# A change to a kernel

A Trainium2 kernel in raw Bass. Each change is traced through the code before it is run; then its result is given, and at the end why.

## The inputs

From the reference program:

~~~python
kernel_name = 'mk_adaln_ffn_d2_seqx_r8_5cb313'
~~~

The reference program's inputs, by name, type and shape:

~~~text
x: float32 [8, 128, 512]
itok_B_2_6: int32 [8]
condB_coeff: float32 [8]
mask_Bx4096x4096_ik1: int32 [8, 512, 512]
L0_cond_W_gate: float32 [1376, 512]
L0_cond_W_up: float32 [1376, 512]
L0_cond_W_down: float32 [512, 1376]
L0_cond_A_gate: float32 [1, 16, 16, 512]
L0_cond_B_gate: float32 [1, 16, 1376, 16]
L0_cond_A_up: float32 [1, 16, 16, 512]
L0_cond_B_up: float32 [1, 16, 1376, 16]
L0_cond_A_down: float32 [1, 16, 16, 1376]
L0_cond_B_down: float32 [1, 16, 512, 16]
L0_ffn_lora_A: float32 [8, 16, 512]
L0_ffn_lora_B: float32 [8, 512, 16]
L0_ffn_W: float32 [512, 512]
L0_ffn_bias: float32 [512]
L0_ffn_lora_weights: float32 [8]
L1_cond_W: float32 [512, 512]
L1_cond_b: float32 [512]
L1_ffn_A: float32 [64, 16, 512]
L1_ffn_B: float32 [64, 512, 16]
L1_ffn_Wr: float32 [64, 512]
~~~

## The kernel

This version passes the check below. Parts that the changes do not touch are left out, as marked.

~~~python
from contextlib import ExitStack
import numpy as np
import concourse.bass as bass
from concourse import mybir
F32 = mybir.dt.float32
F32R = mybir.dt.float32r
I32 = mybir.dt.int32
ALU = mybir.AluOpType
ACT = mybir.ActivationFunctionType
AX_X = mybir.AxisListType.X
P = 128
BATCH, SEQ, D = 8, 128, 512
T = BATCH * SEQ
KD = D // P
HALF = T // 2
PAIR = 2 * SEQ
NPAIR = BATCH // 2
F = 1376
FT = -(-F // P)
FPAD = FT * P
RANK = 16
ADAPTERS = 16
LORA_SCALE = 0.5
FFN_SCALE = 2.0
MOE_SCALE = 2.0
EXPERTS = 64
TOPK = 16
JT = EXPERTS * RANK // P
PREP = 5
DVE_SPLITS = 4
WC_RAW = 4
W0_AFTER = ((0, 1), (2,), (3,), ())
NEG = -3.0e38
WARM_UP = 10
AD_LOADS_AFTER = 3
AD_SPLITS_AFTER = (5, 6, 7, 8)
KB = 1024
AM_SLOTS = 4
H_ORDER = [(j + dj, s) for j in range(0, JT, AM_SLOTS) for s in range(2) for dj in range(AM_SLOTS)]
HALF_TAIL = len(H_ORDER) - AM_SLOTS
def build(nc, x_t, itok, itok_rows, row_base, coeff, mask_w, w_gu, w_dn, a_gu, a_dn, b_gu, b_dn,
          lora_a, lora_b, lora_w, w0_t, bias0, w1_t, bias1, wr_t, a_moe, b_moe, consts, out):
    with ExitStack() as ctx:
        base = -(-nc.sbuf_base // 32) * 32
        def sem(name):
            return ctx.enter_context(nc.semaphore(name))
        def at(name, shape, dtype, offset):
            return nc.alloc_sbuf_tensor_at(name, shape, dtype, offset=base + offset)
        R_CONST = 0
        R_X = R_CONST + 11 * KB // 4
        R_U = R_X + 32 * KB
        R_T = R_U + 40 * KB
        R_S = R_T + 8 * KB
        R_AD = R_S + 4 * KB
        R_ACT = R_AD + 32 * KB
        assert base + R_ACT + 88 * KB <= nc.sbuf_usable_end
        const_sb = at("const_sb", [P, 448], F32, R_CONST)
        block_mask = const_sb[:, 0:PAIR]
        ident = const_sb[:, PAIR:PAIR + P]
        ident2 = const_sb[:, PAIR + P:PAIR + P + EXPERTS]
        small = R_CONST + 448 * 4
        bias0_sb = at("bias0_sb", [P, KD], F32, small)
# ... lines 63 to 74 left out
        def slots(name, shape, dtype, offset):
            return [at(f"{name}{u}", shape, dtype, R_U + 20 * KB * u + offset) for u in range(2)]
# ... lines 77 to 80 left out
        b_st = slots("b_st", [P, NPAIR, 2, P], F32R, 16 * KB)
        t_st = at("t_st", [P, NPAIR, 2, PAIR], F32R, R_T)
        glu = at("glu", [P, 2, HALF], F32, R_S)
        act = at("act", [P, FT * 2 * T], F32R, R_ACT)
        st = R_ACT + 40 * KB
        x_raw = at("x_raw", [P, KD, T], F32, st)
        a_raw = at("a_raw", [P, BATCH, KD, 2, RANK], F32, st + 16 * KB)
        a_st = at("a_st", [P, KD * NPAIR, 2, 2, 32], F32R, st + 20 * KB)
        t_raw = at("t_raw", [P, NPAIR, PAIR], F32, st + 28 * KB)
        warm = at("warm", [P, P + 1], F32, st + 32 * KB)
        ad_st = at("ad_st", [P, FT * NPAIR, 4, 32], F32R, R_AD)
# ... lines 92 to 95 left out
        bd_st = at("bd_st", [P, NPAIR, D], F32R, R_X + 24 * KB)
        td_st = at("td_st", [P, NPAIR, PAIR], F32R, R_T)
        td_raw = at("td_raw", [P, NPAIR, PAIR], F32, R_S)
        d_hl = at("d_hl", [P, 2, KD, T], F32R, R_U)
        la_hl = at("la_hl", [P, 2, D], F32R, R_U + 20 * KB)
# ... lines 101 to 104 left out
        w0_hl = at("w0_hl", [P, 2, KD, D], F32R, R_X)
        x2 = at("x2", [P, KD, T], F32, R_ACT + 56 * KB)
        w1_raw = at("w1_raw", [P, KD, D], F32, R_AD + 16 * KB)
        wc_raw = [at(f"wc_raw{n}", [P, KD, D], F32, place) for n, place in enumerate(
# ... lines 109 to 116 left out
        wr_st = at("wr_st", [P, KD, 2, EXPERTS], F32R, R_ACT + 50 * KB)
        s_sb = at("s_sb", [P, HALF], F32, R_ACT + 52 * KB)
        score = at("score", [P, 4, EXPERTS], F32, R_AD + 12 * KB)
        left1 = at("left1", [P, 4, EXPERTS], F32, R_AD + 13 * KB)
        left2 = at("left2", [P, 4, EXPERTS], F32, R_AD + 14 * KB)
        expo = at("expo", [P, 4, EXPERTS], F32, R_AD + 15 * KB)
        gate2 = at("gate2", [P, 4, 2, EXPERTS], F32, R_ACT + 54 * KB)
        gate_x = at("gate_x", [P, 2, HALF], F32, R_AD)
        am_raw = at("am_raw", [P, 2, KD, P], F32, R_AD + 4 * KB)
        am_hl = at("am_hl", [P, AM_SLOTS, 2, KD, P], F32R, R_X)
        hg_raw = at("hg_raw", [P, 2, HALF], F32, R_AD + 8 * KB)
        hg = [at(f"hg{n}", [P, 2, 2, T], F32R, place) for n, place in enumerate(
            (R_X + 16 * KB, R_ACT, R_ACT + 16 * KB, R_ACT + 32 * KB))]
        bm_raw = at("bm_raw", [P, 2, JT, P], F32, R_U + 32 * KB)
        bm_hl = at("bm_hl", [P, 2, 2, JT, P], F32R, R_AD + 16 * KB)
        ps = ctx.enter_context(nc.psum_tensor("ps", [P, 8, 512], F32))
        dma_itok, dma_const, dma_small = sem("dma_itok"), sem("dma_const"), sem("dma_small")
        dma_w_first = [[sem(f"dma_w_first{u}_{k}") for k in range(KD)] for u in range(2)]
        dma_rows, row_step = sem("dma_rows"), sem("row_step")
        warm_set = sem("warm_set")
        dma_x0 = [sem(f"dma_x0_{k}") for k in range(KD)]
        dma_x1 = [sem(f"dma_x1_{k}") for k in range(KD)]
        dma_w = [sem(f"dma_w{u}") for u in range(2)]
        dma_b = [sem(f"dma_b{u}") for u in range(2)]
        dma_a, dma_ad = sem("dma_a"), sem("dma_ad")
        dma_wd = [sem(f"dma_wd{u}") for u in range(2)]
        dma_bd, dma_lora, dma_ffn_w = sem("dma_bd"), sem("dma_lora"), sem("dma_ffn_w")
        dma_x2 = [sem(f"dma_x2_{s}") for s in range(2)]
        dma_mask = [sem(f"dma_mask{u}") for u in range(WC_RAW)]
        dma_cond_w, dma_l1 = sem("dma_cond_w"), sem("dma_l1")
        dma_am = [sem(f"dma_am{u}") for u in range(2)]
        dma_bm = [sem(f"dma_bm{u}") for u in range(2)]
        dma_out = sem("dma_out")
        x_hi, x_lo = sem("x_hi"), sem("x_lo")
        w_hi, w_lo, b_hi, b_lo = sem("w_hi"), sem("w_lo"), sem("b_hi"), sem("b_lo")
        a_hi, a_lo = sem("a_hi"), sem("a_lo")
        t_ready, t_masked, t_hi, t_lo = sem("t_ready"), sem("t_masked"), sem("t_hi"), sem("t_lo")
        gate_ready, up_ready = sem("gate_ready"), sem("up_ready")
        silu_done, glu_done, act_hi, act_lo = sem("silu_done"), sem("glu_done"), sem("act_hi"), sem("act_lo")
        ad_hi, ad_lo = sem("ad_hi"), sem("ad_lo")
        td_ready, td_masked, td_hi, td_lo = sem("td_ready"), sem("td_masked"), sem("td_hi"), sem("td_lo")
        wd_hi, wd_lo, bd_hi, bd_lo = sem("wd_hi"), sem("wd_lo"), sem("bd_hi"), sem("bd_lo")
        down_tiles, d_ready, d_hi, d_lo = sem("down_tiles"), sem("d_ready"), sem("d_hi"), sem("d_lo")
        lb_scaled, lora_hi, lora_lo = sem("lb_scaled"), sem("lora_hi"), sem("lora_lo")
        w0_ready, w0_sum, w0_hi, w0_lo = sem("w0_ready"), sem("w0_sum"), sem("w0_hi"), sem("w0_lo")
        x2_ready, x2_done = sem("x2_ready"), sem("x2_done")
        coeff_done, wc_formed, wc_added = sem("coeff_done"), sem("wc_formed"), sem("wc_added")
        wc_hi, xs_hi, xs_lo = sem("wc_hi"), sem("xs_hi"), sem("xs_lo")
        wc_lo, wc_lo_late = sem("wc_lo"), sem("wc_lo_late")
        c_ready, c_done, ct_ready, ct_hi, ct_lo = sem("c_ready"), sem("c_done"), sem("ct_ready"), sem("ct_hi"), sem("ct_lo")
        wr_hi, wr_lo = sem("wr_hi"), sem("wr_lo")
        s_ready, s_copied, score_ready = sem("s_ready"), sem("s_copied"), sem("score_ready")
        top_step, shifted, exp_done, gate_done = sem("top_step"), sem("shifted"), sem("exp_done"), sem("gate_done")
        gate_tr, late_banks_free = sem("gate_tr"), sem("late_banks_free")
        am_hi, am_lo, h_ready, hg_mul, hg_hi, hg_lo = (sem("am_hi"), sem("am_lo"), sem("h_ready"), sem("hg_mul"),
                                                      sem("hg_hi"), sem("hg_lo"))
        bm_hi, bm_lo, o_ready = sem("bm_hi"), sem("bm_lo"), sem("o_ready")
        def ranks(b):
            return slice(RANK * (b % 2), RANK * (b % 2) + RANK)
        def a_part(stack, m, h, par):
            return stack[:].rearrange("q (k p) m h r -> q k p m h r", p=NPAIR)[:, :, :, m, h, ranks(par)]
        def a_own(m, par):
            return a_raw[:].rearrange("q (p two) k m r -> q k p two m r", two=2)[:, :, :, par, m]
        block = ctx.enter_context(nc.Block())
        @block.sync
        def _(sp):
            for k in range(KD):
                sp.dma_start(x_raw[:, k, 0:HALF], x_t[:, k, 0:HALF]).then_inc(dma_x0[k], 16)
            for k in range(KD):
                sp.dma_start(w_raw[1][:, :, k], w_gu[1, :, :, k]).then_inc(dma_w_first[1][k], 16)
            for k in range(KD):
                sp.dma_start(x_raw[:, k, HALF:T], x_t[:, k, HALF:T]).then_inc(dma_x1[k], 16)
            sp.wait_ge(dma_itok, 16)
            for b in range(BATCH):
# ... lines 191 to 197 left out
            def load_tile(f, slot):
                for made in (w_hi, w_lo):
                    sp.wait_ge(made, 2 * KD + f - 3)
                sp.dma_start(w_raw[slot][:], w_gu[bass.ds(f, 1)]).then_inc(dma_w[slot], 16)
            with sp.Fori(0, (FT - 3) // 2) as i:
                for u in range(2):
                    load_tile(2 * i + 2 + u, u)
# ... lines 205 to 212 left out
            def load_wd(f):
                sp.wait_ge(wd_hi, f - 1)
                sp.wait_ge(wd_lo, f - 1)
                sp.dma_start(wd_raw[:, f % 2], w_dn[f]).then_inc(dma_wd[f % 2], 16)
            def load_mask(b):
                if b >= WC_RAW:
                    sp.wait_ge(wc_lo, b - WC_RAW + 1)
                    sp.wait_ge(wc_hi, b - WC_RAW + 1)
                elif b == 3:
                    sp.wait_ge(w0_lo, KD)
                    sp.wait_ge(w0_hi, KD)
                sp.dma_start(wc_raw[b % WC_RAW][:].bitcast(I32), mask_w[b]).then_inc(dma_mask[b % WC_RAW], 16)
# ... lines 225 to 237 left out
                    load_mask(4)
            sp.wait_ge(down_tiles, 7)
            sp.dma_start(bias1_sb[:], bias1.partition_broadcast(P)).then_inc(dma_l1, 16)
            sp.dma_start(wr_raw[:], wr_t).then_inc(dma_l1, 16)
            load_mask(5)
            sp.wait_ge(d_ready, 2 * KD)
            for s in range(2):
                half = slice(s * HALF, s * HALF + HALF)
                sp.dma_start(x2[:, :, half], x_t[:, :, half]).then_inc(dma_x2[s], 16)
            load_mask(6)
            load_mask(7)
            def load_am(j):
                if j >= 2:
                    sp.wait_ge(am_hi, j - 1)
                    sp.wait_ge(am_lo, j - 1)
                sp.dma_start(am_raw[:, j % 2], a_moe[j]).then_inc(dma_am[j % 2], 16)
            sp.wait_ge(wc_hi, 5)
            sp.wait_ge(wc_lo_late, 5 - DVE_SPLITS)
            for j in range(4):
                load_am(j)
            sp.wait_ge(wc_hi, BATCH)
            sp.wait_ge(wc_lo_late, BATCH - DVE_SPLITS)
            for o in range(2):
                sp.dma_start(bm_raw[:, o], b_moe[o]).then_inc(dma_bm[o], 16)
            for j in range(4, JT):
                load_am(j)
            for o in range(2, KD):
                sp.wait_ge(bm_hi, o - 1)
                sp.wait_ge(bm_lo, o - 1)
                sp.dma_start(bm_raw[:, o % 2], b_moe[o]).then_inc(dma_bm[o % 2], 16)
            for n in range(2 * KD):
                o, s = n // 2, n % 2
                sp.wait_ge(late_banks_free, 4 + n + 1)
                half = slice(s * HALF, s * HALF + HALF)
                sp.dma_start(out[o, :, half], x2[:, o, half]).then_inc(dma_out, 16)
            sp.wait_ge(dma_out, 16 * 2 * KD)
        @block.gpsimd
        def _(pool):
            for k in range(2, KD):
                pool.dma_start(w_raw[0][:, :, k], w_gu[0, :, :, k]).then_inc(dma_w_first[0][k], 16)
            pool.dma_start(itok_sb[:], itok).then_inc(dma_itok, 16)
            pool.dma_start(itok_own[:], itok_rows).then_inc(dma_rows, 16)
            pool.dma_start(row_sb[:], row_base).then_inc(dma_rows, 16)
            pool.wait_ge(dma_rows, 32)
            nc.gpsimd.tensor_scalar(itok_first[:], itok_own[:], RANK, None, ALU.mult).then_inc(row_step, 1)
            pool.wait_ge(row_step, 1)
            nc.gpsimd.tensor_tensor(row_of[:], row_sb[:], itok_first[:].unsqueeze(1).broadcast_to([P, FT, NPAIR]),
                                    ALU.add).then_inc(row_step, 1)
            pool.wait_ge(row_step, 2)
            def load_b(f):
                for p in range(NPAIR):
                    nc.gpsimd.indirect_dma_start(
                        b_raw[f % 2][:, p].rearrange("q m f -> q (m f)"), None, b_gu,
                        bass.IndirectOffsetOnAxis(ap=row_of[:, f, p:p + 1], axis=0)).then_inc(dma_b[f % 2], 16)
            def load_ad():
                pool.wait_ge(dma_itok, 16)
                for b in range(BATCH):
                    adapter = pool.value_load(itok_sb[0:1, b:b + 1], min_val=0, max_val=ADAPTERS - 1)
                    pool.dma_start(ad_raw[:, b].rearrange("q f r -> q (f r)"),
                                   a_dn[bass.ds(adapter, 1)]).then_inc(dma_ad, 16)
            def split_ad(b):
                own = ad_st[:].rearrange("q (f p) c r -> q f p c r", p=NPAIR)[:, :, b // 2]
                nc.gpsimd.tensor_copy(own[:, :, 0:3, ranks(b)],
                                      ad_raw[:, b].unsqueeze(2).broadcast_to([P, FT, 3, RANK])).then_inc(ad_hi, 1)
                pool.wait_ge(ad_hi, b + 1)
                nc.gpsimd.tensor_tensor(own[:, :, 3, ranks(b)], ad_raw[:, b],
                                        own[:, :, 0, ranks(b)].bitcast(F32), ALU.subtract).then_inc(ad_lo, 1)
# ... lines 305 to 324 left out
            for b in range(BATCH):
                pool.wait_ge(wc_formed, b + 1)
                wc = wc_raw[b % WC_RAW]
                nc.gpsimd.tensor_tensor(wc[:], wc[:], w1_raw[:], ALU.add).then_inc(wc_added, 1)
            for b in range(DVE_SPLITS, BATCH):
                pool.wait_ge(wc_hi, b + 1)
# ... lines 331 to 333 left out
            def am_low(j):
                pool.wait_ge(am_hi, j + 1)
                nc.gpsimd.tensor_tensor(am_hl[:, j % AM_SLOTS, 1], am_raw[:, j % 2], am_hl[:, j % AM_SLOTS, 0].bitcast(F32),
                                        ALU.subtract).then_inc(am_lo, 1)
            def bm_low(o):
                pool.wait_ge(bm_hi, o + 1)
                nc.gpsimd.tensor_tensor(bm_hl[:, o % 2, 1], bm_raw[:, o % 2], bm_hl[:, o % 2, 0].bitcast(F32),
                                        ALU.subtract).then_inc(bm_lo, 1)
            for j in range(JT):
                am_low(j)
            for o in range(KD):
                bm_low(o)
        @block.scalar
        def _(act_e):
            def copy(out, in_):
                return nc.scalar.activation(out, in_, ACT.Copy)
            def x_high(k, s):
                if s == 0:
                    act_e.wait_ge(dma_x0[k], 16)
                else:
                    act_e.wait_ge(dma_x1[k], 16)
                half = slice(s * HALF, s * HALF + HALF)
                copy(x_hl[:, 0, k, half], x_raw[:, k, half]).then_inc(x_hi, 1)
            def split_w(f, slot, use):
                act_e.wait_ge(dma_w[slot], 16 * (use - 1))
                if not isinstance(f, int) or f >= 2:
                    act_e.wait_ge(up_ready, 2 * f - 2)
                copy(w_hl[slot][:, 0], w_raw[slot][:]).then_inc(w_hi, 1)
            def split_b(f, slot, use):
                act_e.wait_ge(dma_b[slot], 64 * use)
                copy(b_st[slot][:], b_raw[slot][:]).then_inc(b_hi, 1)
            def split(f, slot, use):
                split_w(f, slot, use)
                split_b(f, slot, use)
            def evacuate(f, bank, first=False):
                for s in range(2):
                    act_e.wait_ge(gate_ready, 2 * f + s + 1)
                    if not first:
                        act_e.wait_ge(act_lo, 2 * f + s - 1)
                    nc.scalar.activation(glu[:, s], ps[:, 4 * bank + 2 * s], ACT.Silu).then_inc(silu_done, 1)
                    act_e.wait_ge(glu_done, 2 * f + s + 1)
                    copy(act[:, bass.ds(f * (2 * T) + s * HALF, HALF)], glu[:, s]).then_inc(act_hi, 1)
            for k in range(2):
                act_e.dma_start(w_raw[0][:, :, k], w_gu[0, :, :, k]).then_inc(dma_w_first[0][k], 16)
            act_e.wait_ge(warm_set, 1)
            nc.scalar.activation(warm[:, P:P + 1], warm[:, 0:1], ACT.Silu)
            def w_first_high(u, k):
                act_e.wait_ge(dma_w_first[u][k], 16)
                copy(w_hl[u][:, 0, :, k], w_raw[u][:, :, k]).then_inc(w_hi, 1)
# ... lines 383 to 394 left out
            for g in range(2):
                two = slice(2 * g, 2 * g + 2)
                act_e.wait_ge(t_masked, 2 * g + 2)
                copy(t_st[0:64, two, 0], t_raw[0:64, two]).then_inc(t_hi, 1)
# ... lines 399 to 415 left out
            def wd_high(f):
                act_e.wait_ge(dma_wd[f % 2], 16 * (f // 2 + 1))
                if f < 2:
                    act_e.wait_ge(up_ready, 2 * FT)
                else:
                    act_e.wait_ge(down_tiles, f - 1)
                copy(wd_hl[:, f % 2, 0], wd_raw[:, f % 2]).then_inc(wd_hi, 1)
            def form(b):
                act_e.wait_ge(dma_mask[b % WC_RAW], 16 * (b // WC_RAW + 1))
                act_e.wait_ge(coeff_done, 2)
                wc = wc_raw[b % WC_RAW]
                nc.scalar.activation(wc[:], wc[:].bitcast(I32), ACT.Identity, bias=coeff_neg[:, b:b + 1],
                                     scale=coeff2[:, b:b + 1]).then_inc(wc_formed, 1)
            def wc_high(b):
                act_e.wait_ge(wc_added, b + 1)
                if b < 3:
                    act_e.wait_ge(down_tiles, 2 * b + 2)
                elif b == 3:
                    act_e.wait_ge(d_ready, 2 * KD)
                elif b == 4:
                    act_e.wait_ge(x2_ready, 2 * KD)
                else:
                    act_e.wait_ge(c_ready, b - PREP + 1)
                copy(wc_hl[b % PREP][:, 0], wc_raw[b % WC_RAW][:]).then_inc(wc_hi, 1)
            def xs_high(b):
                act_e.wait_ge(x2_done, KD if b < BATCH // 2 else 2 * KD)
                if b >= 2:
                    act_e.wait_ge(c_ready, b - 1)
                copy(xs_hl[:, b % 2, 0], x2[:, :, b * SEQ:b * SEQ + SEQ]).then_inc(xs_hi, 1)
            def ct_high(b):
                act_e.wait_ge(ct_ready, b + 1)
                copy(c_hl[:, 0, :, b * SEQ:b * SEQ + SEQ],
                     ps[:, 2 + b % 2].rearrange("p (o t) -> p o t", t=SEQ)).then_inc(ct_hi, 1)
            def am_high(j):
                act_e.wait_ge(dma_am[j % 2], 16 * (j // 2 + 1))
                if j < AM_SLOTS:
                    act_e.wait_ge(c_ready, 5)
                else:
                    act_e.wait_ge(h_ready, H_ORDER.index((j - AM_SLOTS, 1)) + 1)
                copy(am_hl[:, j % AM_SLOTS, 0], am_raw[:, j % 2]).then_inc(am_hi, 1)
            def s_copy(s):
                act_e.wait_ge(s_ready, s + 1)
                copy(s_sb[:], ps[:, 4]).then_inc(s_copied, 1)
            def exponent(s):
                act_e.wait_ge(shifted, s + 1)
                nc.scalar.activation(expo[:], expo[:], ACT.Exp).then_inc(exp_done, 1)
            def gate_copy(s):
                act_e.wait_ge(gate_tr, s + 1)
                copy(gate_x[:, s], ps[:, 6]).then_inc(late_banks_free, 2)
            wd_high(0)
            wd_high(1)
# ... lines 467 to 480 left out
            for s in range(2):
                for o in range(KD):
                    act_e.wait_ge(d_ready, KD * s + o + 1)
                    copy(d_hl[:, 0, o, s * HALF:s * HALF + HALF], ps[:, 4 * s + o]).then_inc(d_hi, 1)
            act_e.wait_ge(dma_l1, 32)
            copy(wr_st[:, :, 0], wr_raw[:]).then_inc(wr_hi, 1)
# ... lines 487 to 501 left out
                    am_high(1)
                if b == 5:
                    s_copy(0)
            ct_high(BATCH - 1)
            exponent(0)
            am_high(2)
            am_high(3)
            def hg_high(n):
                j, s = H_ORDER[n]
                act_e.wait_ge(hg_mul, n + 1)
                copy(hg[j // 2][:, j % 2, 0, s * HALF:s * HALF + HALF], hg_raw[:, n % 2]).then_inc(hg_hi, 1)
            def bm_high(o):
                act_e.wait_ge(dma_bm[o % 2], 16 * (o // 2 + 1))
                if o >= 2:
                    act_e.wait_ge(o_ready, 2 * o - 2)
                copy(bm_hl[:, o % 2, 0], bm_raw[:, o % 2]).then_inc(bm_hi, 1)
            s_copy(1)
            gate_copy(0)
            exponent(1)
            for n in range(4):
                hg_high(n)
            gate_copy(1)
            for n in range(4, 2 * JT):
                if 4 <= n < 8:
                    am_high(n)
                hg_high(n)
                if n in (8, 10):
                    bm_high((n - 8) // 2)
            for o in range(2, KD):
                bm_high(o)
        @block.vector
        def _(dve):
            def low(out, whole, high):
                return nc.vector.tensor_tensor(out, whole, high.bitcast(F32), ALU.subtract)
            def x_low(k, s):
                n = KD * s + k
                dve.wait_ge(x_hi, n + 1)
                half = slice(s * HALF, s * HALF + HALF)
                low(x_hl[:, 1, k, half], x_raw[:, k, half], x_hl[:, 0, k, half]).then_inc(x_lo, 1)
            def w_low(f, slot):
                dve.wait_ge(w_hi, 2 * KD + f - 1)
                low(w_hl[slot][:, 1], w_raw[slot][:], w_hl[slot][:, 0]).then_inc(w_lo, 1)
            def b_low(f, slot):
                dve.wait_ge(b_hi, f + 1)
                for m, rows in enumerate((slice(64, 96), slice(0, 32))):
                    low(b_st[slot][rows, :, m], b_raw[slot][rows, :, m], b_st[slot][rows, :, m]).then_inc(b_lo, 1)
            def evacuate(f, bank):
                for s in range(2):
                    dve.wait_ge(silu_done, 2 * f + s + 1)
                    dve.wait_ge(up_ready, 2 * f + s + 1)
                    done = nc.vector.tensor_tensor(glu[:, s], glu[:, s], ps[:, 4 * bank + 2 * s + 1], ALU.mult)
                    done.then_inc(glu_done, 1)
                    dve.wait_ge(act_hi, 2 * f + s + 1)
                    low(act[:, bass.ds(f * (2 * T) + T + s * HALF, HALF)], glu[:, s],
                        act[:, bass.ds(f * (2 * T) + s * HALF, HALF)]).then_inc(act_lo, 1)
            nc.vector.memset(warm[:], 0.0).then_inc(warm_set, 1)
            def w_first_low(u, k):
                dve.wait_ge(w_hi, KD * u + k + 1)
                low(w_hl[u][:, 1, :, k], w_raw[u][:, :, k], w_hl[u][:, 0, :, k]).then_inc(w_lo, 1)
            for k in range(KD):
                x_low(k, 0)
# ... lines 563 to 573 left out
            def t_mask(p):
                dve.wait_ge(t_ready, p + 1)
                nc.vector.tensor_tensor(t_raw[:, p], ps[:, 6 + p % 2, 0:PAIR], block_mask, ALU.mult).then_inc(t_masked, 1)
            def t_low(g):
                two = slice(2 * g, 2 * g + 2)
                dve.wait_ge(t_hi, 4 * g + 2)
                low(t_st[96:128, two, 0], t_raw[0:32, two], t_st[0:32, two, 0]).then_inc(t_lo, 1)
                low(t_st[32:64, two, 1], t_raw[64:96, two], t_st[64:96, two, 1]).then_inc(t_lo, 1)
# ... lines 582 to 589 left out
            evacuate(1, 1)
            with dve.Fori(0, (FT - 3) // 2) as i:
                for u in range(2):
                    w_low(2 * i + 3 + u, 1 - u)
# ... lines 594 to 596 left out
            dve.wait_ge(dma_lora, 32)
            nc.vector.tensor_scalar(lb_raw[:], lb_raw[:], lora_w_sb[:, 0:1], FFN_SCALE, ALU.mult,
                                    ALU.mult).then_inc(lb_scaled, 1)
            dve.wait_ge(lora_hi, 1)
            low(la_hl[:, 1], la_raw[:], la_hl[:, 0]).then_inc(lora_lo, 1)
            dve.wait_ge(lora_hi, 2)
            low(lb_hl[:, 1], lb_raw[:], lb_hl[:, 0]).then_inc(lora_lo, 1)
            nc.vector.tensor_scalar(coeff2[:], coeff_sb[:], 2.0, None, ALU.mult).then_inc(coeff_done, 1)
            nc.vector.tensor_scalar(coeff_neg[:], coeff_sb[:], -1.0, None, ALU.mult).then_inc(coeff_done, 1)
            evacuate(FT - 1, 0)
            def wd_low(f):
                dve.wait_ge(wd_hi, f + 1)
                low(wd_hl[:, f % 2, 1], wd_raw[:, f % 2], wd_hl[:, f % 2, 0]).then_inc(wd_lo, 1)
# ... lines 610 to 613 left out
            for p in range(NPAIR):
                dve.wait_ge(td_ready, p + 1)
                nc.vector.tensor_tensor(td_raw[:, p], ps[:, 4 + p, 0:PAIR], block_mask, ALU.mult).then_inc(td_masked, 1)
                for k in W0_AFTER[p]:
                    dve.wait_ge(w0_ready, k + 1)
                    nc.vector.tensor_tensor(w0_raw[:, k], w0_raw[:, k], ps[:, k % 2], ALU.add).then_inc(w0_sum, 1)
            for p in range(NPAIR):
                dve.wait_ge(td_hi, p + 1)
# ... lines 622 to 627 left out
            def x2_add(s):
                dve.wait_ge(dma_x2[s], 16)
                for o in range(KD):
                    half = slice(s * HALF, s * HALF + HALF)
                    dve.wait_ge(x2_ready, KD * s + o + 1)
                    nc.vector.scalar_tensor_tensor(x2[:, o, half], ps[:, 4 * s + o], bias0_sb[:, o:o + 1],
                                                   x2[:, o, half], ALU.add, ALU.add).then_inc(x2_done, 1)
            def wc_low(b):
                dve.wait_ge(wc_hi, b + 1)
                low(wc_hl[b % PREP][:, 1], wc_raw[b % WC_RAW][:], wc_hl[b % PREP][:, 0]).then_inc(wc_lo, 1)
            def xs_low(b):
                dve.wait_ge(xs_hi, b + 1)
                low(xs_hl[:, b % 2, 1], x2[:, :, b * SEQ:b * SEQ + SEQ], xs_hl[:, b % 2, 0]).then_inc(xs_lo, 1)
            def c_bias(b):
                dve.wait_ge(c_ready, b + 1)
                if b >= 2:
                    dve.wait_ge(ct_ready, b - 1)
                nc.vector.tensor_tensor(c_tok[:, b % 2], ps[:, b % 2], bias1_sb[:], ALU.add).then_inc(c_done, 1)
            def ct_low(b):
                dve.wait_ge(ct_hi, b + 1)
                cols = slice(b * SEQ, b * SEQ + SEQ)
                low(c_hl[:, 1, :, cols], ps[:, 2 + b % 2].rearrange("p (o t) -> p o t", t=SEQ),
                    c_hl[:, 0, :, cols]).then_inc(ct_lo, 1)
            steps = [0]
            def step(ins):
                steps[0] += 1
                ins.then_inc(top_step, 1)
                dve.wait_ge(top_step, steps[0])
            def route_first8(s):
                dve.wait_ge(score_ready, s + 1)
                step(nc.vector.tensor_copy(score[:], ps[:, 5, 0:4 * EXPERTS].rearrange("p (t e) -> p t e", t=4)))
                for t in range(4):
                    last = nc.vector.max(top8[:, t, 0], score[:, t])
                step(last)
                nc.vector.tensor_tensor(expo[:], score[:], top8[:, :, 0, 0:1].broadcast_to([P, 4, EXPERTS]),
                                        ALU.subtract).then_inc(shifted, 1)
                for t in range(4):
                    last = nc.vector.match_replace(left1[:, t], top8[:, t, 0], score[:, t], NEG)
                step(last)
            def route_next8():
                for t in range(4):
                    last = nc.vector.max(top8[:, t, 1], left1[:, t])
                step(last)
                for t in range(4):
                    last = nc.vector.match_replace(left2[:, t], top8[:, t, 1], left1[:, t], NEG)
                step(last)
                step(nc.vector.tensor_tensor(left2[:], left2[:], score[:], ALU.not_equal))
            def route_gates(s):
                dve.wait_ge(exp_done, s + 1)
                step(nc.vector.tensor_tensor(left1[:], expo[:], left2[:], ALU.mult))
                step(nc.vector.tensor_reduce(gate_sum[:], left1[:], AX_X, ALU.add))
                step(nc.vector.reciprocal(gate_inv[:], gate_sum[:]))
                if s:
                    dve.wait_ge(gate_tr, s)
                for t in range(4):
                    last = nc.vector.tensor_scalar(
                        gate2[:, t], left1[:, t].unsqueeze(1).broadcast_to([P, 2, EXPERTS]),
                        gate_inv[:, t:t + 1], MOE_SCALE, ALU.mult, ALU.mult)
                last.then_inc(gate_done, 1)
# ... lines 687 to 690 left out
            for s in range(2):
                for o in range(KD):
                    half = slice(s * HALF, s * HALF + HALF)
                    dve.wait_ge(d_hi, KD * s + o + 1)
                    low(d_hl[:, 1, o, half], ps[:, 4 * s + o], d_hl[:, 0, o, half]).then_inc(d_lo, 1)
# ... lines 696 to 714 left out
            def hg_gate(n):
                j, s = H_ORDER[n]
                dve.wait_ge(h_ready, n + 1)
                dve.wait_ge(late_banks_free, 2 * (s + 1))
                if n >= 2:
                    dve.wait_ge(hg_hi, n - 1)
                    dve.wait_ge(hg_lo, n - 1)
                nc.vector.tensor_tensor(hg_raw[:, n % 2], ps[:, n % 4], gate_x[:, s],
                                        ALU.mult).then_inc(hg_mul, 1)
            def hg_low(n):
                j, s = H_ORDER[n]
                half = slice(s * HALF, s * HALF + HALF)
                dve.wait_ge(hg_hi, n + 1)
                low(hg[j // 2][:, j % 2, 1, half], hg_raw[:, n % 2], hg[j // 2][:, j % 2, 0, half]).then_inc(hg_lo, 1)
            route_first8(1)
            hg_gate(0)
            hg_gate(1)
            hg_low(0)
            route_next8()
            hg_low(1)
            hg_gate(2)
            route_gates(1)
            hg_low(2)
            hg_gate(3)
            hg_low(3)
            for n in range(4, 2 * JT):
                hg_gate(n)
                if n >= 5:
                    hg_low(n - 1)
            hg_low(2 * JT - 1)
            for n in range(2 * KD):
                o, s = n // 2, n % 2
                half = slice(s * HALF, s * HALF + HALF)
                dve.wait_ge(o_ready, n + 1)
                nc.vector.tensor_tensor(x2[:, o, half], ps[:, 4 + n % 4], x2[:, o, half], ALU.add)\
                    .then_inc(late_banks_free, 1)
        @block.tensor
        def _(pe):
            def mm3(out, w_high, w_low, m_high, m_low, start, stop):
                nc.tensor.matmul(out, w_high, m_high, start=start, stop=False)
                nc.tensor.matmul(out, w_high, m_low, start=False, stop=False)
                return nc.tensor.matmul(out, w_low, m_high, start=False, stop=stop)
            def halves(s):
                return slice(s * HALF, s * HALF + HALF)
            def project(slot, bank, m, s, first=False, part=range(KD)):
                for k in part:
                    if first:
                        pe.wait_ge(x_hi, KD * s + k + 1)
                        pe.wait_ge(x_lo, KD * s + k + 1)
                    mm3(ps[:, 4 * bank + 2 * s + m], w_hl[slot][:, 0, m, k], w_hl[slot][:, 1, m, k],
                        x_hl[:, 0, k, halves(s)], x_hl[:, 1, k, halves(s)], k == 0, False)
            def adapt(slot, bank, m, s):
                for h in range(2):
                    last = nc.tensor.matmul(ps[:, 4 * bank + 2 * s + m, h * PAIR:h * PAIR + PAIR],
                                            b_st[slot][:, 2 * s + h, m], t_st[:, 2 * s + h, m],
                                            start=False, stop=h == 1)
                last.then_inc(up_ready if m else gate_ready, 1)
            pe.wait_ge(warm_set, 1)
            for _ in range(WARM_UP):
                nc.tensor.matmul(ps[:, 7, 0:P], warm[:, 0:P], warm[:, 0:P], start=True, stop=True)
            def project_first(u, k):
                pe.wait_ge(w_hi, KD * u + k + 1)
                pe.wait_ge(x_hi, k + 1)
                for m in range(2):
                    nc.tensor.matmul(ps[:, 4 * u + m], w_hl[u][:, 0, m, k], x_hl[:, 0, k, halves(0)],
                                     start=k == 0, stop=False)
                pe.wait_ge(x_lo, k + 1)
                for m in range(2):
                    nc.tensor.matmul(ps[:, 4 * u + m], w_hl[u][:, 0, m, k], x_hl[:, 1, k, halves(0)],
                                     start=False, stop=False)
                pe.wait_ge(w_lo, KD * u + k + 1)
                for m in range(2):
                    nc.tensor.matmul(ps[:, 4 * u + m], w_hl[u][:, 1, m, k], x_hl[:, 0, k, halves(0)],
                                     start=False, stop=False)
            for u in range(2):
# ... lines 790 to 796 left out
            for p in range(NPAIR):
                cols = slice(p * PAIR, p * PAIR + PAIR)
                if p >= 2:
                    pe.wait_ge(t_masked, p - 1)
                for k in range(KD):
                    stack = a_st[:, NPAIR * k + p].rearrange("p m h r -> p (m h r)")
                    for h in range(2):
                        last = nc.tensor.matmul(ps[:, 6 + p % 2, 0:PAIR], stack, x_hl[:, h, k, cols],
                                                start=(k == 0 and h == 0), stop=(k == KD - 1 and h == 1))
                last.then_inc(t_ready, 1)
# ... lines 807 to 821 left out
            def tile_half(f, u, s):
                pe.wait_ge(silu_done, 2 * f + s - 3)
                project(u, u, 0, s)
                if s == 0:
                    pe.wait_ge(b_hi, f + 1)
                    pe.wait_ge(b_lo, 2 * f + 2)
                adapt(u, u, 0, s)
                pe.wait_ge(glu_done, 2 * f + s - 3)
                project(u, u, 1, s)
                adapt(u, u, 1, s)
            with pe.Fori(0, (FT - 3) // 2) as i:
                for u in range(2):
                    f = 2 * i + 2 + u
# ... lines 835 to 842 left out
            def act_part(f, h, lo, n):
                at0 = f * 2 * T + h * T + lo
                return act[:, at0:at0 + n]
# ... lines 846 to 848 left out
            for p in range(NPAIR):
                for f in range(FT):
# ... lines 851 to 853 left out
                    for h in range(2):
                        last = nc.tensor.matmul(ps[:, 4 + p, 0:PAIR], stack,
                                                act_part(f, h, p * PAIR, PAIR),
                                                start=(f == 0 and h == 0), stop=(f == FT - 1 and h == 1))
                last.then_inc(td_ready, 1)
# ... lines 859 to 862 left out
                for k in W0_AFTER[p]:
                    if k >= 2:
                        pe.wait_ge(w0_sum, k - 1)
                    cols = slice(k * P, k * P + P)
                    mm3(ps[:, k % 2], la_hl[:, 0, cols], la_hl[:, 1, cols], lb_hl[:, 0], lb_hl[:, 1], True,
                        True).then_inc(w0_ready, 1)
            pe.wait_ge(glu_done, 2 * FT)
            for f in range(FT):
                pe.wait_ge(wd_hi, f + 1)
                pe.wait_ge(wd_lo, f + 1)
                for s in range(2):
# ... lines 874 to 878 left out
                    for o in range(KD):
                        cols = slice(o * P, o * P + P)
                        last = mm3(ps[:, 4 * s + o], wd_hl[:, f % 2, 0, cols], wd_hl[:, f % 2, 1, cols],
                                   act_part(f, 0, s * HALF, HALF), act_part(f, 1, s * HALF, HALF), f == 0, False)
                        if f == FT - 1:
                            pe.wait_ge(bd_hi, 1)
# ... lines 885 to 887 left out
                            for h in range(2):
                                last = nc.tensor.matmul(ps[:, 4 * s + o, h * PAIR:h * PAIR + PAIR],
                                                        bd_st[:, 2 * s + h, cols], td_st[:, 2 * s + h],
                                                        start=False, stop=h == 1)
                            last.then_inc(d_ready, 1)
# ... lines 893 to 896 left out
            for s in range(2):
                pe.wait_ge(d_lo, KD * s + KD)
                for o in range(KD):
                    cols = slice(o * P, o * P + P)
                    for k in range(KD):
                        last = mm3(ps[:, 4 * s + o], w0_hl[:, 0, k, cols], w0_hl[:, 1, k, cols],
                                   d_hl[:, 0, k, halves(s)], d_hl[:, 1, k, halves(s)], k == 0, k == KD - 1)
                    last.then_inc(x2_ready, 1)
            def cond(b):
# ... lines 906 to 916 left out
                for k in range(KD):
                    last = mm3(ps[:, b % 2], xs_hl[:, b % 2, 0, k], xs_hl[:, b % 2, 1, k],
                               wc_hl[b % PREP][:, 0, k], wc_hl[b % PREP][:, 1, k], k == 0, k == KD - 1)
                last.then_inc(c_ready, 1)
            def turn(b):
                pe.wait_ge(c_done, b + 1)
                if b >= 2:
                    pe.wait_ge(ct_lo, b - 1)
                for o in range(KD):
                    last = nc.tensor.transpose(ps[:, 2 + b % 2, o * SEQ:o * SEQ + SEQ],
                                               c_tok[:, b % 2, o * P:o * P + P], ident)
                last.then_inc(ct_ready, 1)
            def scores(s):
                pe.wait_ge(ct_hi, 4 * s + 4)
                pe.wait_ge(ct_lo, 4 * s + 4)
                pe.wait_ge(x2_done, 2 * KD)
                pe.wait_ge(wr_hi, 1)
                pe.wait_ge(wr_lo, 1)
                for k in range(KD):
                    for h in range(2):
                        last = nc.tensor.matmul(ps[:, 4], wr_st[:, k].rearrange("p h e -> p (h e)"),
                                                c_hl[:, h, k, halves(s)], start=(k == 0 and h == 0),
                                                stop=(k == KD - 1 and h == 1))
                last.then_inc(s_ready, 1)
            def turn_scores(s):
                pe.wait_ge(s_copied, s + 1)
                for t in range(4):
                    last = nc.tensor.matmul(ps[:, 5, t * EXPERTS:(t + 1) * EXPERTS], s_sb[:, t * P:t * P + P],
                                            ident2, start=True, stop=True)
                last.then_inc(score_ready, 1)
            def turn_gates(s):
                pe.wait_ge(gate_done, s + 1)
                if s:
                    pe.wait_ge(late_banks_free, 2)
                for t in range(4):
                    last = nc.tensor.transpose(ps[:, 6, t * P:t * P + P],
                                               gate2[:, t].rearrange("p c e -> p (c e)"), ident)
                last.then_inc(gate_tr, 1)
            def experts(n, part=range(KD)):
                j, s = H_ORDER[n]
                pe.wait_ge(am_hi, j + 1)
                pe.wait_ge(am_lo, j + 1)
                if n >= 4:
                    pe.wait_ge(hg_mul, n - 3)
                for k in part:
                    last = mm3(ps[:, n % 4], am_hl[:, j % AM_SLOTS, 0, k], am_hl[:, j % AM_SLOTS, 1, k],
                               c_hl[:, 0, k, halves(s)], c_hl[:, 1, k, halves(s)], k == 0, k == KD - 1)
                    if k == KD - 1:
                        last.then_inc(h_ready, 1)
            cond(0)
            for b in range(1, BATCH):
                cond(b)
                if b == 5:
                    scores(0)
                turn(b - 1)
                if b == 6:
                    turn_scores(0)
            pe.wait_ge(c_done, BATCH - 1)
            experts(0, range(1))
            turn(BATCH - 1)
            experts(0, range(1, KD))
            scores(1)
            experts(1)
            turn_scores(1)
            turn_gates(0)
            pe.wait_ge(ct_lo, BATCH)
            experts(2)
            experts(3)
            experts(4)
            experts(5)
            turn_gates(1)
            for n in range(6, 2 * JT):
                experts(n)
            with pe.Fori(0, KD // 2) as i:
                for u in range(2):
                    o = 2 * i + u
                    pe.wait_ge(bm_hi, o + 1)
                    pe.wait_ge(bm_lo, o + 1)
                    for s in range(2):
                        pe.wait_ge(late_banks_free, 2 * o + s + 1)
                        pe.wait_ge(hg_lo, HALF_TAIL + AM_SLOTS * s)
                        for j in range(JT):
                            last = mm3(ps[:, 4 + 2 * u + s], bm_hl[:, u, 0, j], bm_hl[:, u, 1, j],
                                       hg[j // 2][:, j % 2, 0, halves(s)], hg[j // 2][:, j % 2, 1, halves(s)], j == 0, j == JT - 1)
                        last.then_inc(o_ready, 1)
def constants():
    row, col = np.arange(P)[:, None], np.arange(PAIR)[None, :]
    own = (row % 32) // RANK == col // SEQ
    eye = np.eye(P)
    return np.concatenate([LORA_SCALE * own, eye, eye[:, :EXPERTS] + eye[:, EXPERTS:]], 1).astype(np.float32)
def rows_of_tiles():
    row = np.arange(P)[:, None, None] % RANK
    tile = ADAPTERS * RANK * np.arange(FT)[None, :, None]
    return np.broadcast_to(row + tile, (P, FT, NPAIR)).astype(np.int32)
def features_first(w, tiles):
    return w.T.reshape(tiles, P, -1).transpose(1, 0, 2)
def kernel(x, itok_B_2_6, condB_coeff, mask_Bx4096x4096_ik1, L0_cond_W_gate, L0_cond_W_up, L0_cond_W_down,
           L0_cond_A_gate, L0_cond_B_gate, L0_cond_A_up, L0_cond_B_up, L0_cond_A_down, L0_cond_B_down,
           L0_ffn_lora_A, L0_ffn_lora_B, L0_ffn_W, L0_ffn_bias, L0_ffn_lora_weights, L1_cond_W, L1_cond_b,
           L1_ffn_A, L1_ffn_B, L1_ffn_Wr):
    import concourse.bacc as bacc
    from concourse.bass_utils import run_bass_kernel_spmd
    def pad_f(w, axis):
        widths = [(0, 0)] * w.ndim
        widths[axis] = (0, FPAD - F)
        return np.pad(w, widths)
    a = {k: np.asarray(v) for k, v in locals().items() if isinstance(v, np.ndarray) or hasattr(v, "dtype")}
    w_gu = np.stack([pad_f(a["L0_cond_W_gate"], 0), pad_f(a["L0_cond_W_up"], 0)])
    w_gu = w_gu.reshape(2, FT, P, KD, P).transpose(1, 4, 0, 3, 2)
    w_dn = pad_f(a["L0_cond_W_down"], 1).T.reshape(FT, P, D)
    b_t = {m: a[f"L0_cond_B_{m}"][0].transpose(0, 2, 1) for m in ("gate", "up", "down")}
    a_gu = np.stack([a["L0_cond_A_gate"][0], a["L0_cond_A_up"][0]])
    b_gu = np.stack([pad_f(b_t["gate"], 2), pad_f(b_t["up"], 2)])
    ins = {
        "x_t": features_first(a["x"].reshape(T, D), KD),
        "itok": a["itok_B_2_6"].reshape(1, BATCH),
        "itok_rows": np.tile(np.repeat(a["itok_B_2_6"].reshape(NPAIR, 2).T, RANK, axis=0), (4, 1)),
# ... lines 1034 to 1050 left out
        "wr_t": features_first(a["L1_ffn_Wr"], KD),
        "a_moe": a["L1_ffn_A"].transpose(1, 0, 2).reshape(JT, P, KD, P).transpose(0, 3, 2, 1),
        "b_moe": a["L1_ffn_B"].transpose(2, 0, 1).reshape(JT, P, KD, P).transpose(2, 1, 0, 3),
        "consts": constants(),
    }
    ins = {k: np.ascontiguousarray(v) for k, v in ins.items()}
    nc = bacc.Bacc("TRN2", target_bir_lowering=False, num_devices=1)
    args = [nc.dram_tensor(k, v.shape, mybir.dt.from_np(v.dtype), kind="ExternalInput").ap() for k, v in ins.items()]
    out = nc.dram_tensor("out", (KD, P, T), F32, kind="ExternalOutput").ap()
# ... lines 1060 to 1063 left out
~~~

## The check

Each version is built for the chip and then run in the instruction-level simulator with its race detector on. The run must end, and the outputs must be finite and agree with the reference within bounds. A version can fail by a data race, a semaphore race, a deadlock, NaN or inf, wrong values, a read of memory that it has not written, or a refusal by the build. The simulator fills memory that was never written with NaN and refuses most reads of bytes that still belong to an earlier tile.

## Change 1, to the kernel above

~~~diff
--- before.py
+++ after.py
@@ -146,7 +146,7 @@
         dma_cond_w, dma_l1 = sem("dma_cond_w"), sem("dma_l1")
         dma_am = [sem(f"dma_am{u}") for u in range(2)]
         dma_bm = [sem(f"dma_bm{u}") for u in range(2)]
-        dma_out = sem("dma_out")
+        dma_out, dma_out_pair = sem("dma_out"), sem("dma_out_pair")
         x_hi, x_lo = sem("x_hi"), sem("x_lo")
         w_hi, w_lo, b_hi, b_lo = sem("w_hi"), sem("w_lo"), sem("b_hi"), sem("b_lo")
         a_hi, a_lo = sem("a_hi"), sem("a_lo")
@@ -265,12 +265,15 @@
                 sp.wait_ge(bm_hi, o - 1)
                 sp.wait_ge(bm_lo, o - 1)
                 sp.dma_start(bm_raw[:, o % 2], b_moe[o]).then_inc(dma_bm[o % 2], 16)
-            for n in range(2 * KD):
+            for n in range(2 * KD - 1):
                 o, s = n // 2, n % 2
                 sp.wait_ge(late_banks_free, 4 + n + 1)
                 half = slice(s * HALF, s * HALF + HALF)
                 sp.dma_start(out[o, :, half], x2[:, o, half]).then_inc(dma_out, 16)
+            sp.wait_ge(late_banks_free, 4 + 2 * KD + 1)
+            sp.dma_start(out[KD - 1, :, T - PAIR:T], x2[:, KD - 1, T - PAIR:T]).then_inc(dma_out, 16)
             sp.wait_ge(dma_out, 16 * 2 * KD)
+            sp.wait_ge(dma_out_pair, 16)
         @block.gpsimd
         def _(pool):
             for k in range(2, KD):
@@ -529,6 +532,8 @@
                     bm_high((n - 8) // 2)
             for o in range(2, KD):
                 bm_high(o)
+            act_e.wait_ge(late_banks_free, 4 + 2 * KD)
+            act_e.dma_start(out[KD - 1, :, HALF:T - PAIR], x2[:, KD - 1, HALF:T - PAIR]).then_inc(dma_out_pair, 16)
         @block.vector
         def _(dve):
             def low(out, whole, high):
@@ -742,11 +747,16 @@
                 if n >= 5:
                     hg_low(n - 1)
             hg_low(2 * JT - 1)
-            for n in range(2 * KD):
+            for n in range(2 * KD - 1):
                 o, s = n // 2, n % 2
                 half = slice(s * HALF, s * HALF + HALF)
                 dve.wait_ge(o_ready, n + 1)
                 nc.vector.tensor_tensor(x2[:, o, half], ps[:, 4 + n % 4], x2[:, o, half], ALU.add)\
+                    .then_inc(late_banks_free, 1)
+            for h in range(2):
+                pair = slice(HALF + h * PAIR, HALF + h * PAIR + PAIR)
+                dve.wait_ge(o_ready, 2 * KD + h)
+                nc.vector.tensor_tensor(x2[:, KD - 1, pair], ps[:, 7 - 3 * h, 0:PAIR], x2[:, KD - 1, pair], ALU.add)\
                     .then_inc(late_banks_free, 1)
         @block.tensor
         def _(pe):
@@ -987,18 +997,24 @@
             turn_gates(1)
             for n in range(6, 2 * JT):
                 experts(n)
-            with pe.Fori(0, KD // 2) as i:
-                for u in range(2):
-                    o = 2 * i + u
-                    pe.wait_ge(bm_hi, o + 1)
-                    pe.wait_ge(bm_lo, o + 1)
-                    for s in range(2):
-                        pe.wait_ge(late_banks_free, 2 * o + s + 1)
-                        pe.wait_ge(hg_lo, HALF_TAIL + AM_SLOTS * s)
-                        for j in range(JT):
-                            last = mm3(ps[:, 4 + 2 * u + s], bm_hl[:, u, 0, j], bm_hl[:, u, 1, j],
-                                       hg[j // 2][:, j % 2, 0, halves(s)], hg[j // 2][:, j % 2, 1, halves(s)], j == 0, j == JT - 1)
-                        last.then_inc(o_ready, 1)
+            def combine(o, u, s, bank, cols):
+                for j in range(JT):
+                    last = mm3(bank, bm_hl[:, u, 0, j], bm_hl[:, u, 1, j],
+                               hg[j // 2][:, j % 2, 0, cols], hg[j // 2][:, j % 2, 1, cols], j == 0, j == JT - 1)
+                last.then_inc(o_ready, 1)
+            for o in range(KD):
+                u = o % 2
+                pe.wait_ge(bm_hi, o + 1)
+                pe.wait_ge(bm_lo, o + 1)
+                for s in range(2):
+                    pe.wait_ge(late_banks_free, 2 * o + s + 1)
+                    pe.wait_ge(hg_lo, HALF_TAIL + AM_SLOTS * s)
+                    if 2 * o + s < 2 * KD - 1:
+                        combine(o, u, s, ps[:, 4 + 2 * u + s], halves(s))
+            for h in range(2):
+                if h == 1:
+                    pe.wait_ge(late_banks_free, 4 + 5)
+                combine(KD - 1, 1, 1, ps[:, 7 - 3 * h, 0:PAIR], slice(HALF + h * PAIR, HALF + h * PAIR + PAIR))
 def constants():
     row, col = np.arange(P)[:, None], np.arange(PAIR)[None, :]
     own = (row % 32) // RANK == col // SEQ
~~~

### Trace

**Step 1, hunks in order.**
- Semaphores: `dma_out_pair` is added beside `dma_out`.
- Sync queue: the store loop runs n = 0..6. A store of `x2[:, 3, 768:1024]` follows on `dma_out`, then a wait on `dma_out_pair`.
- Scalar queue: after the last `bm_high`, a wait on `late_banks_free` and a DMA of `x2[:, 3, 512:768]`.
- Vector: the last full-half add becomes two 256-column adds, from `ps[:, 7, 0:256]` and `ps[:, 4, 0:256]`.
- Tensor: the `Fori` becomes a Python loop with `combine`. The n = 7 group splits into h = 0 in bank 7 and h = 1 in bank 4.

**Step 2, constants and slices.** KD = 4, T = 1024, HALF = 512, PAIR = 256, JT = 8. `slice(HALF + h * PAIR, ...)` gives 512:768 for h = 0 and 768:1024 for h = 1. `HALF:T - PAIR` is 512:768 and `T - PAIR:T` is 768:1024. Together the slices cover 512:1024 once in the adds and once in the stores. `ps[:, 7 - 3 * h, 0:PAIR]` is bank 7, then bank 4, on both the tensor and the vector side.

**Step 3, do the `o_ready` counts still name the right group?** The tensor loop calls `combine` under `if 2 * o + s < 2 * KD - 1`, for n = 0..6, giving increments 1..7. At o = 3, s = 1 only the waits run. The two pair groups give 8 and 9. The vector loop waits n + 1, so 1..7, and the pair loop waits `2 * KD + h`, so 8 and 9. All increments come from the tensor engine, whose matmuls complete in program order per the Trainium skill's "TensorE: Matmul & The Clock Gate", so 8 means h = 0 is in bank 7. The counts agree.

**Step 4, `late_banks_free`.** Two `gate_copy` calls give 2 each, total 4. Vector adds seven, then two: 5..11, 12, 13. Sync waits `4 + n + 1`: 5 for n = 0, 8 for n = 3, 11 for n = 6, then `4 + 2 * KD + 1` = 13. Scalar waits 12, exactly the h = 0 add. Could another increment meet these values? The vector additions come after `hg_gate(2 * JT - 1)`, with s = 1, whose `late_banks_free` wait is `2 * (s + 1)` = 4. So the four units from scalar precede every unit from the final adds, and 12 cannot be reached without the eighth add.

**Step 5, is each bank free before it is rewritten?** First trips: n = 0 waits 1, n = 1 waits 2, n = 2 waits 3, n = 3 waits 4; these are the values the removed `Fori` produced. For n = 0, `s_copy(1)`, the reader of bank 4, precedes `gate_copy(0)` on the scalar queue. Middle trip, n = 4: bank 4, wait 5, which is the add of n = 0. n = 6: bank 6, wait 7, the add of n = 2. At o = 3, s = 1 the wait is 8, the add of n = 3, the last reader of bank 7. Thus the h = 0 group may start there.

**Step 6, h = 1 in bank 4.** Its previous occupant is n = 4, read by the vector add that raises the semaphore to 9. The code has `pe.wait_ge(late_banks_free, 4 + 5)`. That is 9. While h = 1 runs, vector may be reading banks 5, 6 or 7, never 4: its own read of bank 4 waits for `o_ready` 9. No two engines meet in a bank, which is what the PSUM page's collision rule demands.

**Step 7, accumulation bits.** `combine` starts with `j == 0` on the first of three products and stops at j = 7. In bank 7 the h = 0 group covers columns 0:256; its start clears the bank's bits, and columns 256:512 are neither accumulated nor read afterwards. The h = 1 group is alone in bank 4. There is no second open group in either bank, so no partial sum is lost.

**Step 8, operands of the pair groups.** `bm_hl[:, 1]` for o = 3 is covered by `pe.wait_ge(bm_hi, 4)` and `pe.wait_ge(bm_lo, 4)`, issued at o = 3. No later write of slot 1 exists, since `bm_high` ends at o = 3. `hg` columns 512:1024 need every s = 1 piece: HALF_TAIL = 16 - 4 = 12, and the s = 1 wait is 16, run on the skipped trip as well. Does rewriting slot 0 or 1 of `bm_hl` still wait for its readers? `bm_high(2)` waits `o_ready` 2 and `bm_high(3)` waits 4, the finish of o = 0 and o = 1. These counts are unaltered.

**Step 9, can anything wait in a cycle?** Scalar's new wait comes after all `bm_high` work and every `hg_high`, so it blocks nothing else needed by tensor or vector. Tensor's wait for 9 needs the n = 4 add, which needs `o_ready` 5, already issued. Vector h = 0 needs only the bank 7 group. Sync waits 13, reached after h = 1. All waits have increments ahead of them.

**Step 10, the stores.** Scalar's DMA reads 512:768 after 12, while vector may write 768:1024: disjoint bytes. The two output ranges are disjoint as well. DMA completion is not issue order, but the end waits take totals: `dma_out` gets 7 + 1 = 8 DMAs, 128 = `16 * 2 * KD`; `dma_out_pair` gets one DMA, 16. No intermediate value of either is waited on. Both stores have landed before sync finishes.

**Step 11, legality.** The adds have one PSUM input, one SBUF input and a float32 SBUF output. The matmuls have 256 columns inside one bank, with F32R operands as the other `mm3` calls on `PAIR`-like ranges have. The scalar queue can issue plain DMAs. `h * PAIR` offsets are 4-byte aligned. One semaphore is added to about 120 listed, below the 256 on the core, of which some are reserved. The Python loop gives immediate waits and indices equal to the loop's, with no register left over.

**Step 12, left-out lines.** Parts of `cond` and the host wrapper are unseen; the diff does not touch them.

**Step 13, weighing.** No fault was found. The riskiest new access is the h = 1 group's write into bank 4 ahead of the vector's last adds; `pe.wait_ge(late_banks_free, 4 + 5)` closes it, with `o_ready` 9 guarding the read back. The forecast is that the version passes.

Verdict before the run: it passes the check (chance of passing: 95 in 100).

### Result

The version passed the check. It also gave the right result on a Trainium2 chip.

## Why change 1 passed

A near version failed with a data race:

~~~text
PsumBankConflict: PSUM bank conflict (core 0): PE WRITE(ps) and the earlier DVE READ(ps) both use PSUM bank 4, partitions 0-31, and nothing orders them: the earlier instruction is DVE instruction #271 and engine PE is only synchronized with DVE instructions through #270.
Prior Instruction I-1770 : DVE TensorTensor wait:S[o_ready]>=5 out=[dt.float32@x2_95_set+2048:[[4096, 128], [1, 512]]] in=[dt.float32@ps_set+2048:[[4096, 128], [1, 512]], dt.float32@x2_95_set+2048:[[4096, 128], [1, 512]]] op=AluOpType.add  update:S[late_banks_free]++1
[cut]
~~~

From that version to this one:

~~~diff
--- before.py
+++ after.py
@@ -1013,4 +1013,6 @@
                         combine(o, u, s, ps[:, 4 + 2 * u + s], halves(s))
             for h in range(2):
+                if h == 1:
+                    pe.wait_ge(late_banks_free, 4 + 5)
                 combine(KD - 1, 1, 1, ps[:, 7 - 3 * h, 0:PAIR], slice(HALF + h * PAIR, HALF + h * PAIR + PAIR))
 def constants():
~~~

The easiest place to break is the group `combine(KD - 1, 1, 1, ps[:, 7 - 3 * h, 0:PAIR], ...)` with h = 1. It writes bank 4, last filled by n = 4 and read by the vector add of n = 4. The last `late_banks_free` wait in the `o` loop, at o = 3, s = 1, asks for 2 * 3 + 1 + 1 = 8. Four units come from the two `gate_copy` calls and four from the adds n = 0..3, so 8 covers the bank 7 reader but not the n = 4 add. `pe.wait_ge(late_banks_free, 4 + 5)` asks for 9, which that add raises.

The near version lacks exactly this wait. Its message names the vector add with `wait:S[o_ready]>=5` reading `ps_set+2048`, which is bank 4, as #271, and says PE is synchronized only through #270, the n = 3 add that gives 8.

The rule comes from the message and the PSUM page: two engines in one bank and quadrant must be ordered, whatever the columns. The read back is kept right by `dve.wait_ge(o_ready, 2 * KD + h)`, 9 for h = 1. The run on a chip was also correct.

The trace in hindsight. The forecast was right, and step 6 decided it: wait 9 against the n = 4 add, the very pair in the near version's message. Step 5 rightly put the loop's last `late_banks_free` wait at 8.

Step 11 is false in "as the other `mm3` calls on `PAIR`-like ranges have". No other printed `mm3` call has a `PAIR`-wide range; the printed 256-column matmuls, such as those in `adapt`, call `nc.tensor.matmul` directly. They use F32R operands, so legality still holds. Its count of about 120 semaphores recounts to 120 before the change.

The result settles the doubts on the totals 128 and 16, the group order and the split stores. Step 12 correctly set the unseen lines aside.

To carry over. When a split accumulation group is moved into another PSUM bank, recompute which read last used that bank and the semaphore value it raises; the wait inherited from the unsplit group may cover only the old bank's reader.
